# A change to a kernel

A Trainium2 kernel in raw Bass. Each change is traced through the code before it is run; then its result is given, and at the end why.

## The inputs

From the reference program:

~~~python
kernel_name = 'mk_pixart_resid_d2_seqx_r8_7837e1'
~~~

The reference program's inputs, by name, type and shape:

~~~text
x: float32 [16, 128, 128]
cond_1024: float32 [16, 128]
ctx_1024: float32 [16, 77, 128]
L0_xcond_attn1_wq: float32 [128, 1024]
L0_xcond_attn1_wk: float32 [128, 1024]
L0_xcond_attn1_wv: float32 [128, 1024]
L0_xcond_attn1_wo: float32 [1024, 128]
L0_xcond_attn1_bo: float32 [128]
L0_xcond_attn2_wq: float32 [128, 1024]
L0_xcond_attn2_wk: float32 [128, 1024]
L0_xcond_attn2_wv: float32 [128, 1024]
L0_xcond_attn2_wo: float32 [1024, 128]
L0_xcond_attn2_bo: float32 [128]
L0_xcond_ff_w1: float32 [128, 1024]
L0_xcond_ff_b1: float32 [1024]
L0_xcond_ff_w2: float32 [512, 128]
L0_xcond_ff_b2: float32 [128]
L0_xcond_norm1_w: float32 [128, 256]
L0_xcond_norm1_b: float32 [256]
L0_xcond_norm2_w: float32 [128, 256]
L0_xcond_norm2_b: float32 [256]
L0_xcond_norm3_w: float32 [128, 256]
L0_xcond_norm3_b: float32 [256]
L0_ffn_sg: float32 [352, 128]
L0_ffn_su: float32 [352, 128]
L0_ffn_sd: float32 [128, 352]
L0_ffn_rg: float32 [7, 352, 128]
L0_ffn_ru: float32 [7, 352, 128]
L0_ffn_rd: float32 [7, 128, 352]
L0_ffn_wr: float32 [7, 128]
L0_ffn_rb: float32 [7]
L1_xcond_q_mu: float32 [1, 1, 128]
L1_xcond_q_logsig: float32 [1, 1, 128]
L1_xcond_lnkv_g: float32 [128]
L1_xcond_lnkv_b: float32 [128]
L1_xcond_lnq_g: float32 [128]
L1_xcond_lnq_b: float32 [128]
L1_xcond_lnm_g: float32 [128]
L1_xcond_lnm_b: float32 [128]
L1_xcond_lnp_g: float32 [128]
L1_xcond_lnp_b: float32 [128]
L1_xcond_wk: float32 [128, 128]
L1_xcond_bk: float32 [128]
L1_xcond_wv: float32 [128, 128]
L1_xcond_bv: float32 [128]
L1_xcond_wq: float32 [128, 128]
L1_xcond_bq: float32 [128]
L1_xcond_wu: float32 [128, 128]
L1_xcond_bu: float32 [128]
L1_xcond_w1: float32 [128, 128]
L1_xcond_b1: float32 [128]
L1_xcond_w2: float32 [128, 128]
L1_xcond_b2: float32 [128]
L1_ffn_w_gate: float32 [128, 8]
L1_ffn_b_gate: float32 [8]
L1_ffn_W1: float32 [8, 128, 512]
L1_ffn_b1: float32 [8, 512]
L1_ffn_W2: float32 [8, 512, 128]
L1_ffn_b2: float32 [8, 128]
~~~

## The kernel

This version passes the check below. Parts that the changes do not touch are left out, as marked.

~~~python
from contextlib import ExitStack
import concourse.bass as bass
from concourse import mybir
F32 = mybir.dt.float32
I32 = mybir.dt.int32
ALU = mybir.AluOpType
ACT = mybir.ActivationFunctionType
X = mybir.AxisListType.X
P = 128
B = 16
D = 128
C = 77
H = 16
DH = 64
INNER = H * DH
NCH = INNER // P
QH = 4
FF = 512
EPS = 1e-5
TOK = B * P
EA, IA = 7, 352
CA = -(-IA // P)
EB, FB = 8, 512
# ... lines 24 to 29 left out
ROW = D + 2
NSLOT = 4
N_STEPS = 12
SCORE_STEP = (0, 1, 2, 3, 4, 5, 6, 7)
SUM_STEP = (1, 2, 3, 4, 5, 6, 7, 8)
TURN_STEP = (2, 3, 4, 5, 7, 8, 9, 10)
EXP_RING = 3
G2_HEADS = (range(0, 3), range(3, 6), range(6, 8), range(8, 11), range(11, 14), range(14, 16))
FILL = [
    (("h2T", "v2_0"), ("g2_5",)),
    (("a2_0", "a2_1"), ("a2_2", "wo2", "rank")),
    (("q1_1",), ("k1_0",)),
    (("k1_1", "a2_3"), ("q1_0",)),
# ... lines 43 to 56 stand in the diff
PROJ_USES = [(n, STREAM[n], "dve" if n in ON_DVE else "act") for parts in FILL for part in parts for n in part]
NBANK = 3
FIRST_TILES = 2
# ... lines 60 to 63 left out
PAD_PARTS = 8
RANK_AT = [last + 3 for _, last in PARTS["a"][:-1]]
SLOT_STEPS = {
# ... lines 67 to 112 left out
def slot_steps(*names):
    found = [(4 * (it + 1) + g + phase, name, it, g) for its, kinds in SLOT_STEPS.items() for name in names if name in kinds
             for it in its for g, phase in zip(ROUTING_AT.get(name, range(4)), kinds[name])]
    return [step[1:] for step in sorted(found)]
# ... lines 117 to 123 stand in the diff
    if name[:2] == "v2":
        return i in V2_BLOCK
    if name == "hT":
        return i in range(len(X_GROUPS))
    if name == "rank":
        return i in RANK_AT
# ... lines 130 to 136 stand in the diff
        for name, _, eng in PROJ_USES:
            if not present(i, name):
# ... lines 139 to 142 left out
            plan[i, name] = (bank, full, done[eng], last[bank])
            last[bank] = (eng, done[eng])
# ... lines 145 to 150 stand in the diff
    return {steps[n]: (*found[n], places.index(n)) for n in places}.get
def last_of(i, *kinds, first=False):
    return [n for n, _, _ in PROJ_USES if n[:2] in kinds and present(i, n)][0 if first else -1]
def is_iteration(i, n):
    return isinstance(i, int) and i == n
def at(i, count):
    return count(i)
def from_one(eng, sem, count):
    if not isinstance(count, int) or count >= 1:
        eng.wait_ge(sem, count)
# ... lines 161 to 165 left out
def program(nc, A, row_names, out):
    PLAN = proj_plan()
    with ExitStack() as ctx:
# ... lines 169 to 171 left out
        def sb1(name, *shape, dt=F32):
            return phase1.enter_context(nc.sbuf_tensor("sb_" + name, list(shape), dt))
        def sem(name):
            return ctx.enter_context(nc.semaphore(name))
        eye = sb("eye", P, P)
# ... lines 177 to 182 left out
        cols = sb("cols", P, 24 + EB * FB // P)
# ... lines 184 to 201 left out
        sent_a, att_or_sent = (sb(n, P, B * ROW) for n in ("sent", "att_or_sent"))
# ... lines 203 to 211 left out
        h1T = sb1("h1T", P, B, P)
        ctxT = sb1("ctxT", P, B * C)
        cond_t = sb1("cond_t", P, B)
        nw = sb1("norm_w", P, 3, 2 * D)
        ada = sb1("ada", P, 3, 2, B)
        watt = sb1("watt", P, 2, 4, INNER)
        w1 = sb1("ff_w1", P, 2 * FF)
        w2 = sb1("ff_w2", P, FF // P, D)
# ... lines 220 to 239 stand in the diff
        phase1.close()
        w2b = sb("w2b", P, EB, FB // P, D)
        b1_cols = cols[:, 24:24 + EB * FB // P].rearrange("p (e c) -> p e c", e=EB)
        b2b = sb("b2b", P, EB, D)
        up_w = sb("up_w", P, NSLOT, 2 * CA * P)
        S = sb("S", P, B, D)
# ... lines 246 to 266 left out
        bex = sb("bex", 1, NR)
        lgmax, nmax, esum, rsum, rcol, nbias = (sb(n, P, B) for n in ("lgmax", "nmax", "esum", "rsum", "rcol", "nbias"))
# ... lines 269 to 281 stand in the diff
            R[name] = rows[:, at_col:at_col + n]
            at_col += n
        wks, wvs, wqTs, wus, w1s, w2s = (slot_w[:, n, :] for n in range(6))
        lnkv_g, lnkv_b, lnq_g, lnq_b, lnm_g, lnm_b, bk, bq, sb1_, bv = (cols[:, 14 + n:15 + n] for n in range(10))
        bank = [ctx.enter_context(nc.psum_tensor(f"bank{n}", [P, 512], F32)) for n in range(8)]
        proj = bank[0:NBANK]
        def quads(t):
            return t[:, :].rearrange("p (h n) -> p h n", h=QH)
        score = [quads(t) for t in bank[3:5]]
        trans = [quads(t) for t in bank[5:7]]
# ... lines 292 to 298 stand in the diff
        pre_T = sem("pre_T")
        pre_act = sem("pre_act")
        proj_full = sem("proj_full")
        emptied = {"act": sem("proj_act"), "dve": sem("proj_dve")}
        score_done, max_done, sub_done, exp_done = (
            sem(n) for n in ("score_done", "max_done", "sub_done", "exp_done"))
        row_sum_done, rden_done, norm_done, T_done, probT_ready, pv_done, o_kept = (
            sem(n) for n in ("row_sum_done", "rden_done", "norm_done", "T_done", "probT_ready", "pv_done", "o_kept"))
        gelu_done = sem("gelu_done")
        ln_step, ln_root = ({s: sem(n + s) for s in ("B", "CA")} for n in ("ln_step", "ln_root"))
# ... lines 309 to 312 left out
        v2_stored, v2_in = sem("v2_stored"), [sem(f"v2_in{n}") for n in range(2)]
# ... lines 314 to 326 left out
        sh_T_done, sh_T_ready, sh_up_done, sh_act_done, sh_h_ready, sh_y_done, sh_added = (
            sem("sh_" + n) for n in ("T_done", "T_ready", "up_done", "act_done", "h_ready", "y_done", "added"))
# ... lines 329 to 333 left out
        var_ready, root_ready = ({k: sem(f"sl_{n}_{k}") for k in "qmo"} for n in ("var_ready", "root_ready"))
        shift_ready, z_normed = ({k: sem(f"sl_{n}_{k}") for k in "qm"} for n in ("shift_ready", "z_normed"))
        zT_done, zT_ready = ({k: sem(f"sl_{n}_{k}") for k in "qm"} for n in ("zT_done", "zT_ready"))
# ... lines 337 to 349 left out
        def tiles(g):
            return range(4 * g, 4 * g + 4)
# ... lines 352 to 357 stand in the diff
        N_SMALL = 4
        NORM_STEPS = 4
# ... lines 360 to 364 left out
        def _(sp):
# ... lines 366 to 370 left out
            sp.dma_start(eye[:, :], A["eye"]).then_inc(ld_small, 16)
            sp.dma_start(cols[:, :], A["cols"]).then_inc(ld_small, 16)
# ... lines 373 to 386 stand in the diff
            sp.dma_start(down[:, :, :, :], A["down"]).then_inc(ld_moe, 16)
            sp.dma_start(tri[:, :], A["tri"]).then_inc(ld_moe, 16)
            sp.dma_start(tok_ids[:, :, :], A["tok_ids"]).then_inc(ld_slot, 16)
            sp.dma_start(wgate[:, :], A["wgate"]).then_inc(ld_slot, 16)
# ... lines 391 to 417 stand in the diff
                         A["cond"].rearrange("b d -> (b d)").partition_broadcast(P)).then_inc(ld_cond, 16)
            def place(x, m):
# ... lines 420 to 462 left out
        def _(pe):
# ... lines 464 to 480 left out
            def use(i, name):
                bank, _, _, free = PLAN[i, name]
                if free is not None:
                    pe.wait_ge(emptied[free[0]], at(i, lambda j: PLAN[j, name][3][1]))
                return proj[bank]
            def qk_proj(i, name, w, src, half, n):
# ... lines 487 to 490 left out
                mm.then_inc(proj_full, 1)
            def v_proj(i, name, w, src, half, n):
                t = use(i, name)
                pe.matmul(t[0:n, :], src, w[:, half * 512:(half + 1) * 512],
# ... lines 495 to 504 stand in the diff
                    pe.wait_ge(sub_done, at(i, lambda t: units_before(t) + u))
                for h in range(QH):
                    for r in range(2):
                        p = slice(DH * r, DH * r + DH)
# ... lines 509 to 512 left out
            def cross_score(i, u, j):
                if not (units_before(i) + u < 2):
                    pe.wait_ge(sub_done, at(i, lambda t: units_before(t) + u - 1))
                first = C * ((i - 1) % 2)
                pe.matmul(score[u % 2][:, :, 0:C], h2T[:, :], g2[:, QH * j:QH * (j + 1), first:first + C],
                          start=True, stop=True).then_inc(score_done, 1)
            def wait_context(i, j):
                made = [(t, f"g2_{n}") for n, some in enumerate(G2_HEADS) if set(some) & set(range(QH * j, QH * (j + 1)))
# ... lines 521 to 543 stand in the diff
                pe.wait_ge(emptied[eng], at(i, lambda j: PLAN[j - ago, name][2]))
            def fill(i, name):
                half = int(name[-1]) if name[-1] in "01" and "_" in name else 0
                if STREAM[name] == "N" and i == -1:
                    pe.wait_ge(pre_act, 1)
                if STREAM[name] == "N" and i + 1 in [first for first, _ in X_GROUPS]:
# ... lines 550 to 561 stand in the diff
                        emptied_by(i, "a2_3")
                    b, t = i - i % 2, use(i, name)
                    for n, h in enumerate(G2_HEADS[int(name[-1])]):
                        mm = pe.matmul(t[:, n * 2 * C:(n + 1) * 2 * C], a2[:, h, :], ctxT[:, b * C:(b + 2) * C],
# ... lines 566 to 591 stand in the diff
                    pe.wait_ge(pre_dve, x_normed(i))
                    for b in range(first, last):
                        mm = pe.transpose(t[:, (b - first) * P:(b - first + 1) * P], z_all[:, b, :], eye[:, :])
                    mm.then_inc(proj_full, 1)
# ... lines 596 to 608 left out
                if name == "ffout":
# ... lines 610 to 613 left out
                    mm.then_inc(proj_full, 1)
# ... lines 615 to 619 left out
                if name == "logit":
                    t = use(i, name)
                    emptied_by(i, "zT")
                    pe.matmul(t[:, 0:EA], zT[:, :], wr[:, :], start=True, stop=True).then_inc(proj_full, 1)
# ... lines 624 to 632 left out
            def iteration(i, S):
                scored, turned = units(S, SCORE_STEP), units(S, TURN_STEP)
                for k in range(N_STEPS):
                    if scored(k) and scored(k)[0] == "A" and scored(k)[1] % 2 == 0:
                        _, j, u = scored(k)
# ... lines 638 to 640 left out
                    if scored(k) and scored(k)[0] == "B":
                        _, j, u = scored(k)
                        if j == 0:
                            emptied_by(i, "h2T")
                        wait_context(i, j)
                        cross_score(i, u, j)
                    for name in FILL[k][0]:
# ... lines 648 to 665 stand in the diff
            turns(1, 5)
            pe.wait_ge(pre_act, 5)
            iteration(0, streams(0))
# ... lines 669 to 679 left out
            def sh_down(g):
                pe.wait_ge(sh_h_ready, CA * (g + 1))
# ... lines 682 to 710 left out
            def turn_rows(x, q, u):
                m, r = NSLOT * q + u + 2, (u + 2) % NSLOT
                if exists(m, NBLK[x]):
                    pe.wait_ge(blk_in[r], 16 * (q + 1 + (u + 2) // NSLOT + IN_BEFORE[x][r]))
                    pe.transpose(bank[0][:, 0:P], blk_x[:, r, 0:D], eye[:, :]).then_inc(xT_done[x], 1)
# ... lines 716 to 841 left out
        def _(act):
            def turned(first, last):
                for g in range(first, last):
                    act.wait_ge(pre_T, g + 1)
                    if g >= 1:
                        ins = act.activation(ctxT[:, 4 * (g - 1) * C:4 * g * C].rearrange("p (n c) -> p n c", n=4),
                                             trans[g % 2][:, :, 0:C], ACT.Copy)
                    else:
                        for b in range(FIRST_TILES):
                            ins = act.activation(h1T[:, b, :], trans[g % 2][:, b, :], ACT.Identity,
                                                 bias=ada[:, 0, 1, b:b + 1], scale=ada[:, 0, 0, b:b + 1])
                    ins.then_inc(pre_act, 1)
            act.wait_ge(pre_dve, PRE_ADA)
            turned(0, 1)
            def empty(i, name, dst, src=None, **kw):
                bank = PLAN[i, name][0]
                act.wait_ge(proj_full, at(i, lambda j: PLAN[j, name][1]))
                act.activation(dst, src(proj[bank]), kw.pop("f", ACT.Copy), **kw).then_inc(emptied["act"], 1)
# ... lines 860 to 863 left out
            def modulated(i, name, dst, norm, b):
                empty(i, name, dst[:, :], lambda t: t[:, 0:P], f=ACT.Identity,
                      bias=ada[:, norm, 1, bass.ds(b, 1)], scale=ada[:, norm, 0, bass.ds(b, 1)])
            def fill(i, name):
                half = int(name[-1]) if "_" in name else 0
# ... lines 869 to 874 stand in the diff
                          lambda t: t[:, 0:len(some) * 2 * C].rearrange("p (c n) -> p c n", n=2 * C))
                if name[:2] in ("q1", "k1"):
                    empty(i, name, {"q1": q1T, "k1": k1T}[name[:2]][:, wide, :], lambda t: chunks(t, P))
                if name[:2] == "v1":
                    empty(i, name, v1[:, head8, :], lambda t: heads(t, P))
# ... lines 880 to 888 stand in the diff
                    for b in range(first, last):
                        ins = act.activation(h1T[:, b, :], proj[PLAN[i, name][0]][:, (b - first) * P:(b - first + 1) * P],
                                             ACT.Identity, bias=ada[:, 0, 1, b:b + 1], scale=ada[:, 0, 0, b:b + 1])
                    ins.then_inc(emptied["act"], 1)
# ... lines 893 to 898 left out
            def second_weights(part):
                tiles_ = slice(*PARTS["a"][part])
                act.wait_ge(exp_in["a"], part + 1)
                act.activation(wgt2[:, tiles_], top2[:, tiles_], ACT.Exp).then_inc(exp_out["a"], 1)
            def iteration(i, S):
                scored, turned = units(S, SCORE_STEP), units(S, TURN_STEP)
                for k in range(N_STEPS):
                    if k == AT["exp"] and i in RANK_AT:
                        second_weights(RANK_AT.index(i))
                    for name in FILL[k][0]:
                        if present(i, name) and name not in ON_DVE:
# ... lines 910 to 935 stand in the diff
            for i in range(1, B + 2):
                iteration(i, streams(i))
# ... lines 938 to 940 left out
            def sh_turned(g):
                act.wait_ge(sh_T_done, g + 1)
                act.activation(group_of(zsT, g), bank[0][:, :], ACT.Copy).then_inc(sh_T_ready, 1)
            sh_turned(0)
            second_weights(len(PARTS["a"]) - 1)
            for g in range(G):
                for c in range(CA):
                    w = min(P, IA - c * P)
                    act.wait_ge(sh_up_done, CA * g + c + 1)
# ... lines 950 to 953 left out
            def turned_rows(x, q, u, nblk):
                m = NSLOT * q + u + 2
                if exists(m, nblk):
                    act.wait_ge(xT_done[x], m + 1)
                    act.activation(blk_xT[:, u % 2, :], bank[0][:, 0:P], ACT.Copy).then_inc(xT_ready[x], 1)
            def step_a(q, u):
                n, v, here = NSLOT * q + u, 1 - u % 2, u % 2
                turned_rows("a", q, u, NR)
                if exists(n + 1, NR):
                    act.wait_ge(up_done["a"], n + 2)
                    act.activation(blk_act[:, v, 0:CA * P], bank[1 + v][:, 0:CA * P], ACT.Silu).then_inc(act_done["a"], 1)
            skewed(NR, step_a)
            act.wait_ge(ld_slot, 48)
            act.activation(es_b[:, :], R["q_logsig"], ACT.Exp).then_inc(exp_out["a"], 1)
# ... lines 968 to 991 left out
            def scaled(it, g, k, scale, bias):
                act.wait_ge(zT_done[k], nth("turn_" + k, it, g))
                act.activation(group_of(zsT, g), bank[2 * g][:, :], ACT.Identity, scale=scale, bias=bias).then_inc(zT_ready[k], 1)
            for step, it, g in slot_steps("norm_q", "scale_q", "exp", "shares", "norm_m", "scale_m", "gelu", "choice_exp"):
# ... lines 996 to 999 left out
                if step == "scale_q" and it == SLOT_ITERS:
                    act.wait_ge(zT_done["q"], nth("turn_q", it, g))
                    act.activation(group_of(zsT, g), bank[2 * g][:, :], ACT.Copy).then_inc(zT_ready["q"], 1)
# ... lines 1003 to 1017 left out
                if step == "gelu":
                    act.wait_ge(hid_done, nth("layer1", it, g))
                    act.activation(group_of(hid, g), bank[2 * g + 1][:, :], ACT.Gelu, bias=sb1_).then_inc(hid_ready, 1)
                if step == "choice_exp":
                    act.wait_ge(exp_in["b"], len(PARTS["b"]))
                    act.activation(hot1[:, 0:EB * B], hot2[:, 0:EB * B], ACT.Exp).then_inc(exp_out["b"], 1)
# ... lines 1024 to 1037 left out
        def _(dve):
# ... lines 1039 to 1061 left out
            def context_moments(g):
                if g == 0:
                    dve.wait_ge(pre_T, 5)
                some = range(4 * g, 4 * g + 4)
# ... lines 1066 to 1117 left out
            def filled(i, name):
                dve.wait_ge(proj_full, at(i, lambda j: PLAN[j, name][1]))
            def stand():
                dve.sem_inc(fence, 1)
            def variances(key, b, parts, between=None):
                stand()
                for n, src, _, _ in parts:
                    ins = dve.bn_stats(st[n][:, :], src)
                ins.then_inc(ln_step[key], 1)
                if between:
                    between()
                dve.wait_ge(ln_step[key], LN_STEPS * b + 1)
                stand()
                for n, _, _, _ in parts:
                    ins = dve.bn_aggr(mv[:, n, :], st[n][:, :])
                ins.then_inc(ln_step[key], 1)
                dve.wait_ge(ln_step[key], LN_STEPS * b + 2)
                stand()
                c = slice(parts[0][0], parts[-1][0] + 1)
                dve.tensor_scalar(rsq[:, 0, c], mv[:, c, 1], EPS, None, ALU.add).then_inc(ln_step[key], 1)
            def normed_parts(key, b, parts):
                dve.wait_ge(ln_root[key], b + 1)
                stand()
                for n, src, dst, ready in parts:
                    dve.tensor_scalar(dst[:, :], src, mv[:, n, 0:1], rstd[:, n:n + 1],
                                      ALU.subtract, ALU.mult).then_inc(ready, 1)
            def residual(i, name, dst, rest):
                filled(i, name)
                dve.tensor_tensor(dst, bank_of(i, name)[:, 0:D], rest, ALU.add).then_inc(emptied["dve"], 1)
                dve.wait_ge(emptied["dve"], at(i, lambda j: PLAN[j, name][2]))
            def tile(t, b):
                return t[:, bass.ds(b, 1), :].rearrange("p a d -> p (a d)")
            def softmax_in(i, s, u):
                n = P if s == "A" else C
                s_in = score[u % 2][:, :, 0:n]
                dve.wait_ge(score_done, at(i, lambda t: units_before(t) + u + 1))
                dve.tensor_reduce(smax[:, u % 2, :], s_in, X, ALU.max).then_inc(max_done, 1)
                dve.wait_ge(max_done, at(i, lambda t: units_before(t) + u + 1))
# ... lines 1156 to 1165 stand in the diff
                dve.reciprocal(rden[:, u % 2, :], row_sum[:, u % 2, :]).then_inc(rden_done, 1)
            rt_steps = {"a": 0, "b": 0}
            def routing(x, part):
# ... lines 1169 to 1201 left out
                if x == "a" and not final:
                    dve.wait_ge(emptied["dve"], PLAN[RANK_AT[part] - 2, "logit"][2])
# ... lines 1204 to 1224 left out
                else:
                    i = RANK_AT[part]
                    filled(i, "rank")
                    dve.tensor_copy(ranks[:, 0:2 * w], bank_of(i, "rank")[:, 0:2 * w]).then_inc(emptied["dve"], 1)
                    dve.wait_ge(emptied["dve"], PLAN[i, "rank"][2])
# ... lines 1230 to 1314 left out
            def iteration(i, S):
                scored, summed = units(S, SCORE_STEP), units(S, SUM_STEP)
                c = i - 2
                for k in range(N_STEPS):
# ... lines 1319 to 1325 stand in the diff
                        variances("B", c, [(2, xb[:, :], zB, z_ready["B"])])
                    if k == AT["wo2"] + 1 and "C" in S:
                        normed_parts("B", c, [(2, xb[:, :], zB, z_ready["B"])])
                    if k == AT["gate"] and "C" in S:
                        filled(i, "gate")
                        dve.tensor_tensor(gpre[:, :, :], bank_of(i, "gate")[:, :].rearrange("p (c n) -> p c n", c=4),
                                          cols[:, 10:14].unsqueeze(2).broadcast_to([P, 4, P]),
                                          ALU.add).then_inc(emptied["dve"], 1)
                    if k == AT["glu"] and "C" in S:
                        filled(i, "lin")
# ... lines 1336 to 1342 stand in the diff
                        if "A" in S:
                            if i == 0:
                                dve.wait_ge(rows_added, 1)
                            if i in [first for first, _ in X_GROUPS]:
                                dve.wait_ge(rows_added, 3 + 2 * [first for first, _ in X_GROUPS].index(i))
                            residual(i, "wo1", xa[:, :], tile(x0b, i))
                            parts += [(1, xa[:, :], zA, z_ready["A"])]
                        if "C" in S:
                            dve.wait_ge(xbx_ready, c + 1)
                            residual(i, "ffout", tile(x_sb, c), xbx[:, :])
# ... lines 1353 to 1362 stand in the diff
                                          ALU.add).then_inc(emptied["dve"], 1)
                    early_norms(i, k)
# ... lines 1365 to 1377 left out
            for g in range(G):
                from_one(dve, sh_y_done, g - 1)
                for c in range(CA):
                    w = min(P, IA - c * P)
                    dve.wait_ge(sh_act_done, CA * g + c + 1)
                    dve.tensor_tensor(sh_h[g % 2][0:w, c, :], bank[1 + CA + c][0:w, :], sh_act[0:w, c, :],
                                      ALU.mult).then_inc(sh_h_ready, 1)
# ... lines 1385 to 1388 left out
            def step_a(q, u):
# ... lines 1390 to 1393 left out
                if exists(n + 1, NR):
                    dve.wait_ge(act_done["a"], n + 2)
                    dve.tensor_tensor(blk_h[:, v, 0:CA * P], bank[3 + v][:, 0:CA * P], blk_act[:, v, 0:CA * P],
                                      ALU.mult).then_inc(h_ready["a"], 1)
# ... lines 1398 to 1414 left out
            def measured(g, src, k):
# ... lines 1416 to 1424 left out
                dve.scalar_tensor_tensor(rsq_all[:, 0, c], mv_all[:, c, 1], 1.0, eps[:, c], ALU.mult, ALU.add).then_inc(var_ready[k], 1)
            def shifted_by(it, g, k):
# ... lines 1427 to 1429 left out
                dve.scalar_tensor_tensor(nbias[:, c], mv_all[:, c, 0], -1.0, rstd_all[:, c], ALU.mult, ALU.mult).then_inc(
# ... lines 1431 to 1433 left out
            for step, it, g in slot_steps("add", "measure_q", "shift_q", "max", "share_sum", "updated", "measure_m", "shift_m",
# ... lines 1435 to 1475 left out
                if step == "centre":
                    scale = es_b[:, :] if it < 0 else R["lnp_g"]
# ... lines 1478 to 1512 left out
        def _(pool):
# ... lines 1514 to 1551 left out
            def early_scatter(i, k):
                for part, rank_at in enumerate(RANK_AT):
# ... lines 1554 to 1558 left out
                    if (i, k) == (rank_at + 2, SCATTER_FROM):
                        pool.wait_ge(zeroed, 32 * PAD_PARTS)
# ... lines 1561 to 1565 left out
                        scatter_one("a", n % 2, first + n // 2)
            def iteration(i, S):
# ... lines 1568 to 1576 stand in the diff
                    if "C" in S and k == AT["wo2"]:
                        norm_root("B", i - 2, 2, 3)
                    if k == AT["sums"] and S & set("AC"):
                        norm_root("CA", i, 0 if "C" in S else 1, 2 if "A" in S else 1)
                    if "C" in S and k == AT["wo2"] + 1:
                        pool.wait_ge(emptied["dve"], at(i, lambda j: PLAN[j, "wo2"][2]))
                        if i == 2:
                            pool.wait_ge(rows_added, 2)
                        if i - 2 in [first for first, _ in X_GROUPS]:
                            pool.wait_ge(rows_added, 4 + 2 * [first for first, _ in X_GROUPS].index(i - 2))
# ... lines 1587 to 1589 left out
                if "A" in S:
                    pool.wait_ge(emptied["dve"], at(i, lambda j: PLAN[j, "wo1"][2]))
# ... lines 1592 to 1601 left out
            pool.wait_ge(ld_rows, 48)
# ... lines 1603 to 1642 left out
                ins = pool.tensor_tensor(group(cb2, g), group(cb2, g), R["b2"].unsqueeze(1).broadcast_to([P, 4, D]), ALU.add)
# ... lines 1644 to 1665 left out
def layout(I):
    import numpy as np
    arr = {
# ... lines 1669 to 1676 stand in the diff
    }
    col_list = [I[f"L0_xcond_norm{n}_b"].reshape(2, D) for n in (1, 2, 3)]
    col_list += [I["L0_xcond_ff_b1"].reshape(2 * FF // P, P)]
# ... lines 1680 to 1698 left out
    for x, n, first in (("a", NREG["a"] * P, 2 * TOK), ("b", NREG["b"] * P, TOK)):
# ... lines 1700 to 1718 left out
~~~

## The check

Each version is built for the chip and then run in the instruction-level simulator with its race detector on. The run must end, and the outputs must be finite and agree with the reference within bounds. A version can fail by a data race, a semaphore race, a deadlock, NaN or inf, wrong values, a read of memory that it has not written, or a refusal by the build. The simulator fills memory that was never written with NaN and refuses most reads of bytes that still belong to an earlier tile.

## Change 1, to the kernel above

~~~diff
--- before.py
+++ after.py
@@ -43,14 +43,17 @@
     (("h3T", "v2_1"), ("g2_4",)),
     (("g2_0", "g2_1", "g2_3"), ("gate",)),
     (("lin",), ()),
-    (("v1_1",), ()),
-    (("wo1",), ("g2_2", "ffout")),
-    ((), ("hT",)),
-    ((), ("v1_0", "zT")),
-    (("logit",), ()),
+    (("v1_1",), ("b2_0",)),
+    (("wo1", "b2_1"), ("g2_2", "ffout")),
+    (("v2_2",), ("hT", "b2_2")),
+    (("b2_3",), ("v2_3",)),
+    (("zT", "v1_0"), ("logit",)),
 ]
+CHUNKS = -(-H * C // P)
+HEAD_END = [QH * C * (j + 1) // P if j + 1 < QH else CHUNKS for j in range(QH)]
+UNIT_CHUNKS = [range(HEAD_END[j - 1] if j else 0, HEAD_END[j]) for j in range(QH)]
 AT = {"wo2": 2, "gate": 5, "gelu": 6, "glu": 6, "sums": 9, "logit": 10, "exp": 5, "rank": 2}
-STREAM = {n: s for s, names in (("A", "wo1"), ("B", "a2_0 a2_1 a2_2 a2_3 g2_0 g2_1 g2_2 g2_3 g2_4 g2_5 h2T v2_0 v2_1"),
+STREAM = {n: s for s, names in (("A", "wo1"), ("B", "a2_0 a2_1 a2_2 a2_3 b2_0 b2_1 b2_2 b2_3 g2_0 g2_1 g2_2 g2_3 g2_4 g2_5 h2T v2_0 v2_1 v2_2 v2_3"),
                                 ("C", "wo2 h3T gate lin ffout zT logit"),
                                 ("X", "hT rank"), ("N", "q1_0 q1_1 k1_0 k1_1 v1_0 v1_1")) for n in names.split()}
 ON_DVE = ("gate", "lin", "ffout", "logit", "wo1", "wo2", "rank")
@@ -117,7 +120,7 @@
 def streams(i):
     return {s for s, b in (("A", i), ("B", i - 1), ("C", i - 2), ("N", i + 1)) if 0 <= b < B}
 def present(i, name):
-    if name[:2] == "a2":
+    if name[:2] in ("a2", "b2"):
         return i == 0
     if name[:2] == "g2":
         return i in range(B) and i % 2 == int(name[-1]) // 3
@@ -130,7 +133,15 @@
     return STREAM[name] in streams(i)
 def v2_blocks(b):
     return -(-C * (b + 1) // P)
-V2_BLOCK = {i: v2_blocks(i) - 1 for i in range(B) if v2_blocks(i) > v2_blocks(i - 1)}
+V2_BLOCK = {i + 1: v2_blocks(i) - 1 for i in range(B) if v2_blocks(i) > v2_blocks(i - 1)}
+def v2_pieces(n):
+    found, last = [], min(P * (n + 1), B * C)
+    for b in range(P * n // C, -(-last // C)):
+        first, end = max(P * n, C * b), min(last, C * (b + 1))
+        found.append((b, first - C * b, end - C * b, first - P * n, end - P * n))
+    return found
+def v2_stores(n):
+    return 2 * sum(len(v2_pieces(m)) for m in range(n))
 def proj_plan():
     full, done, last, plan = 0, {"act": 0, "dve": 0}, [None] * NBANK, {}
     for i in range(-1, B + 2):
@@ -145,6 +156,8 @@
     return plan
 def units_before(i):
     return sum(QH * (("A" in streams(j)) + ("B" in streams(j))) for j in range(-1, i))
+def pairs_before(i):
+    return sum(QH // 2 for j in range(-1, i) if "A" in streams(j))
 def units(S, steps):
     found = [(s, j) for s in "AB" for j in range(QH)]
     places = [n for n, (s, _) in enumerate(found) if s in S]
@@ -220,20 +233,21 @@
         q1T, k1T = (sb1(n, P, NCH, P) for n in ("q1T", "k1T"))
         g2 = sb1("g2", P, H, 2 * C)
         v1 = sb1("v1", P, H, DH)
-        v2 = sb1("v2", C, 2, H, DH)
+        v2 = sb1("v2", P, 2, CHUNKS, D)
         v2_rows = sb1("v2_rows", P, INNER)
         shifted = sb1("shifted", P, 2, QH, P)
         expd = sb1("expd", P, EXP_RING, QH, P)
+        expd2 = sb1("expd2", P, H, C)
         probT = sb1("probT", P, 2, QH, P)
+        probT2 = sb1("probT2", P, CHUNKS, P)
         smax = sb1("smax", P, 2, QH)
         row_sum = sb1("row_sum", P, 2, QH)
         rden = sb1("rden", P, 2, QH)
-        oT = {s: sb1("oT" + s, P, NCH, P) for s in "AB"}
+        oT = sb1("oT", P, NCH, P)
         xa, xb, xbx = (sb1(n, P, D) for n in ("xa", "xb", "xbx"))
         zA, zB, zC = (sb1("z" + s, P, D) for s in "ABC")
         h2T, h3T, zT = (sb1(n, P, P) for n in ("h2T", "h3T", "zT"))
         gpre = sb1("gpre", P, FF // P, P)
-        gact = sb1("gact", P, FF // P, P)
         glu = sb1("glu", P, FF // P, P)
         st = [sb1(f"st{n}", P, 6) for n in range(3)]
         mv, rsq, rstd = sb1("mv", P, 3, 2), sb1("rsq", P, 3, 3), sb1("rstd", P, 3)
@@ -269,13 +283,14 @@
         rows_a = nc.dram_tensor("rows_a", (NREG["a"] * P, ROW), F32, kind="Internal").ap()
         rows_b = nc.dram_tensor("rows_b", (NREG["b"] * P, ROW), F32, kind="Internal").ap()
         back_a = nc.dram_tensor("back_a", (2 * TOK + NREG["a"] * P, D), F32, kind="Internal").ap()
-        v2_all = nc.dram_tensor("v2_all", (B * C, INNER), F32, kind="Internal").ap()
+        v2_all = nc.dram_tensor("v2_all", (B * H * C, D), F32, kind="Internal").ap()
         back_b = nc.dram_tensor("back_b", (TOK + NREG["b"] * P, D), F32, kind="Internal").ap()
-        wq, wk = (watt[:, 0, j, :] for j in range(2))
-        wv = [watt[:, a, 2, :] for a in range(2)]
+        wq, wk, wv = (watt[:, 0, j, :] for j in range(3))
         qk2_w = g2[:, :, :].rearrange("p h n -> p (h n)")[:, 0:2 * NCH * P].rearrange("p (j c n) -> p j c n", j=2, c=NCH)
         a2 = watt[:, 1, 0:2, :].rearrange("p j (h n) -> p (j h) n", n=P)
-        wo = [watt[:, a, 3, :].rearrange("p (c n) -> p c n", c=NCH) for a in range(2)]
+        wo = watt[:, 0, 3, :].rearrange("p (c n) -> p c n", c=NCH)
+        b2 = watt[:, 1, 2:4, :].rearrange("p j n -> p (j n)")
+        vo2_w = sent_a[:, 0:2 * NCH * P].rearrange("p (j c n) -> p j c n", j=2, c=NCH)
         R = {}
         at_col = 0
         for name, n in row_names:
@@ -292,7 +307,7 @@
         pvo = quads(bank[7])
         ld_x, ld_small, ld_att1, ld_att2, ld_ff, ld_ctx = (
             sem(n) for n in ("ld_x", "ld_small", "ld_att1", "ld_att2", "ld_ff", "ld_ctx"))
-        ld_wo2 = sem("ld_wo2")
+        ld_vo2 = sem("ld_vo2")
         ld_x_first, ld_rows, rows_added = sem("ld_x_first"), sem("ld_rows"), sem("rows_added")
         pre_dve = sem("pre_dve")
         pre_ada = sem("pre_ada")
@@ -352,6 +367,8 @@
         NBLK = {"a": NR, "b": NB}
         N_EXP, PICKS = {"a": EA, "b": EB}, {"a": 2, "b": 1}
         IN_BEFORE = {"a": [0] * NSLOT, "b": [len(range(u, NR, NSLOT)) for u in range(NSLOT)]}
+        def exp_of(i, s, j):
+            return expd[:, (QH * i + j) % EXP_RING, :, :] if s == "A" else expd2[:, QH * j:QH * (j + 1), :]
         def first_phase_over(eng):
             eng.wait_ge(emptied["dve"], PLAN[B + 1, "logit"][2])
             eng.wait_ge(z_kept, B + 1)
@@ -373,14 +390,14 @@
             for j in range(3):
                 sp.dma_start(watt[:, 0, j, :], A["att_w"][j]).then_inc(ld_att1, 16)
             sp.dma_start(ctx_n[:, :, :], A["ctx"].rearrange("b c d -> c b d")).then_inc(ld_ctx, 16)
-            sp.dma_start(wv[1], A["att_w"][3]).then_inc(ld_att2, 16)
             for j in range(2):
                 sp.dma_start(qk2_w[:, j, :, :], A["att2_qk"][j].rearrange("(c p) n -> p c n", p=P)).then_inc(ld_att2, 16)
             sp.dma_start(rows[:, :], A["rows"].partition_broadcast(P)).then_inc(ld_rows, 16)
-            sp.dma_start(wo[0], A["att_wo"][0].rearrange("(c p) n -> p c n", p=P)).then_inc(ld_rows, 16)
+            sp.dma_start(wo, A["att_wo"][0].rearrange("(c p) n -> p c n", p=P)).then_inc(ld_rows, 16)
             sp.dma_start(wr[:, :], A["wr_t"]).then_inc(ld_rows, 16)
             load_x(FIRST_TILES, B, ld_x)
-            sp.dma_start(wo[1], A["att_wo"][1].rearrange("(c p) n -> p c n", p=P)).then_inc(ld_wo2, 16)
+            for j, w in enumerate((A["att2_v"], A["att_wo"][1])):
+                sp.dma_start(vo2_w[:, j, :, :], w.rearrange("(c p) n -> p c n", p=P)).then_inc(ld_vo2, 16)
             sp.dma_start(w1[:, :], A["ff_w1"]).then_inc(ld_ff, 16)
             sp.dma_start(w2[:, :, :], A["ff_w2"].rearrange("(c p) n -> p c n", p=P)).then_inc(ld_ff, 16)
             sp.dma_start(gate_up[:, :], A["gate_up"][EA]).then_inc(ld_moe, 16)
@@ -391,27 +408,33 @@
             sp.dma_start(slot_w[:, :, :], A["slot_w"].rearrange("n p d -> p n d")).then_inc(ld_slot, 16)
             def store_values(i):
                 n = V2_BLOCK[i]
-                last = min(P, B * C - P * n)
-                sp.wait_ge(emptied["act"], max(PLAN[i, "v2_0"][2], PLAN[i, "v2_1"][2]))
-                sp.dma_start(v2_all[P * n:P * n + last, :], v2_rows[0:last, :]).then_inc(v2_stored, 16)
+                by_batch = v2_all.rearrange("(b h k) d -> b k h d", h=H, k=C)
+                for half in range(2):
+                    sp.wait_ge(emptied["act"], max(PLAN[i, f"v2_{2 * half + j}"][2] for j in range(2)))
+                    for b, k0, k1, p0, p1 in v2_pieces(n):
+                        sp.dma_start(by_batch[b, k0:k1, 8 * half:8 * half + 8, :],
+                                     v2_rows[p0:p1, :].rearrange("p (h d) -> p h d", h=8)).then_inc(v2_stored, 16)
             def load_values(b):
-                sp.wait_ge(v2_stored, 16 * v2_blocks(b))
+                sp.wait_ge(v2_stored, 16 * v2_stores(v2_blocks(b)))
                 if b >= 2:
-                    sp.wait_ge(pv_done, units_before(b) // 2)
-                sp.dma_start(v2[:, b % 2, :, :].rearrange("c h d -> c (h d)"),
-                             v2_all[C * b:C * (b + 1), :]).then_inc(v2_in[b % 2], 16)
+                    sp.wait_ge(proj_full, PLAN[b, "wo2"][1])
+                whole, first = CHUNKS - 1, H * C * b
+                sp.dma_start(v2[:, b % 2, 0:whole, :],
+                             v2_all[first:first + whole * P, :].rearrange("(c p) d -> p c d", p=P)).then_inc(v2_in[b % 2], 16)
+                sp.dma_start(v2[0:H * C - whole * P, b % 2, whole, :],
+                             v2_all[first + whole * P:first + H * C, :]).then_inc(v2_in[b % 2], 16)
             def values(i):
                 if i in V2_BLOCK:
                     store_values(i)
-                load_values(i)
+                load_values(i - 1)
             def empty_rows(n):
                 for t, pad, x in ((rows_a, A["pad_a"], "a"), (rows_b, A["pad_b"], "b")):
                     each = -(-NREG[x] // PAD_PARTS)
                     part = slice(P * each * n, P * min(each * (n + 1), NREG[x]))
                     sp.dma_start(*(v[part, :].rearrange("(p n) d -> p (n d)", p=P) for v in (t, pad))).then_inc(zeroed, 16)
-            for i in range(B):
+            for i in range(1, B + 1):
                 values(i)
-                if 1 <= i <= PAD_PARTS:
+                if i <= PAD_PARTS:
                     empty_rows(i - 1)
             first_phase_over(sp)
             sp.dma_start(cb2[:, :, :].rearrange("p b d -> p (b d)"),
@@ -495,10 +518,16 @@
                           start=True, stop=True).then_inc(proj_full, 1)
             def turn(i, name, src):
                 pe.transpose(use(i, name)[:, 0:P], src[:, :], eye[:, :]).then_inc(proj_full, 1)
-            def o_proj(i, name, s, w):
+            def o_proj(i, name):
                 t = use(i, name)
                 for c in range(NCH):
-                    mm = pe.matmul(t[:, 0:D], oT[s][:, c, :], w[:, c, :], start=(c == 0), stop=(c == NCH - 1))
+                    mm = pe.matmul(t[:, 0:D], oT[:, c, :], wo[:, c, :], start=(c == 0), stop=(c == NCH - 1))
+                mm.then_inc(proj_full, 1)
+            def cross_out(i, name):
+                t = use(i, name)
+                for c in range(CHUNKS):
+                    k = min(P, H * C - P * c)
+                    mm = pe.matmul(t[:, 0:D], probT2[0:k, c, :], v2[0:k, i % 2, c, :], start=(c == 0), stop=(c == CHUNKS - 1))
                 mm.then_inc(proj_full, 1)
             def score_pair(i, u, j):
                 if not (units_before(i) + u < 2):
@@ -521,23 +550,26 @@
                         for t in (i - 1, i) if present(t, f"g2_{n}") and (t < i or n >= 3)]
                 if made:
                     pe.wait_ge(emptied["act"], max(PLAN[use_][2] for use_ in made))
-            def prob_turn(i, u, s):
-                n = P if s == "A" else C
+            def prob_turn(i, u, s, j):
                 pe.wait_ge(norm_done, at(i, lambda t: units_before(t) + u + 1))
                 if not (units_before(i) + u < 2):
                     pe.wait_ge(probT_ready, at(i, lambda t: units_before(t) + u - 1))
-                for h in range(QH):
-                    mm = pe.transpose(trans[u % 2][0:n, h, :], expd[:, (units_before(i) + u) % EXP_RING, h, 0:n], eye[:, :])
+                if s == "A":
+                    for h in range(QH):
+                        mm = pe.transpose(trans[u % 2][:, h, :], expd[:, (QH * i + j) % EXP_RING, h, :], eye[:, :])
+                else:
+                    for n, c in enumerate(UNIT_CHUNKS[j]):
+                        k = min(P, H * C - P * c)
+                        mm = pe.transpose(trans[u % 2][0:k, n, :],
+                                          expd2[:, :, :].rearrange("p h c -> p (h c)")[:, P * c:P * c + k], eye[:, :])
                 mm.then_inc(T_done, 1)
-            def pv_pair(i, u, s, j):
-                n, v = (P, v1) if s == "A" else (C, v2[:, (i - 1) % 2, :, :])
+            def pv_pair(i, u, j):
                 pe.wait_ge(probT_ready, at(i, lambda t: units_before(t) + u + 1))
-                if not (units_before(i) + u < 2):
-                    pe.wait_ge(o_kept, at(i, lambda t: (units_before(t) + u - 1) // 2))
+                from_one(pe, o_kept, pairs_before(i) + j // 2)
                 for h in range(QH):
                     for r in range(2):
-                        mm = pe.matmul(pvo[DH * r:DH * r + DH, h, :], v[:, 8 * (j // 2) + 2 * h + r, :],
-                                       probT[0:n, (u - 1 + r) % 2, h, :], start=True, stop=True)
+                        mm = pe.matmul(pvo[DH * r:DH * r + DH, h, :], v1[:, 8 * (j // 2) + 2 * h + r, :],
+                                       probT[:, (u - 1 + r) % 2, h, :], start=True, stop=True)
                 mm.then_inc(pv_done, 1)
             def emptied_by(i, name, ago=0):
                 eng = [e for n, _, e in PROJ_USES if n == name][0]
@@ -550,12 +582,20 @@
                     emptied_by([first for first, _ in X_GROUPS].index(i + 1), "hT")
                 if name.startswith("a2"):
                     if name == "a2_0":
-                        pe.wait_ge(ld_att2, 48)
+                        pe.wait_ge(ld_att2, 32)
                     t, j = use(i, name), int(name[-1])
                     p = slice(DH * (j % 2), DH * (j % 2) + DH)
                     for h in range(QH):
                         c = 4 * (j // 2) + h
                         mm = pe.matmul(t[:, h * P:(h + 1) * P], qk2_w[p, 1, c, :], qk2_w[p, 0, c, :], start=True, stop=True)
+                    mm.then_inc(proj_full, 1)
+                if name.startswith("b2"):
+                    if name == "b2_0":
+                        pe.wait_ge(ld_vo2, 32)
+                    t, j = use(i, name), int(name[-1])
+                    for h in range(QH):
+                        c, p = (QH * j + h) // 2, slice(DH * (h % 2), DH * (h % 2) + DH)
+                        mm = pe.matmul(t[:, h * P:(h + 1) * P], vo2_w[p, 0, c, :], vo2_w[p, 1, c, :], start=True, stop=True)
                     mm.then_inc(proj_full, 1)
                 if name.startswith("g2"):
                     if i == 0:
@@ -566,26 +606,25 @@
                                        start=True, stop=True)
                     mm.then_inc(proj_full, 1)
                 if name.startswith("v2"):
-                    if i == 0:
-                        pe.wait_ge(ld_att2, 48)
+                    if i == 1:
+                        emptied_by(0, "b2_3")
                     rows_ = slice(P * V2_BLOCK[i], min(P * V2_BLOCK[i] + P, B * C))
-                    v_proj(i, name, wv[1], ctxT[:, rows_], half, rows_.stop - rows_.start)
+                    v_proj(i, name, b2, ctxT[:, rows_], int(name[-1]), rows_.stop - rows_.start)
                 if name.startswith("q1"):
                     qk_proj(i, name, wq, h1T[:, i + 1, :], half, P)
                 if name.startswith("k1"):
                     qk_proj(i, name, wk, h1T[:, i + 1, :], half, P)
                 if name.startswith("v1"):
-                    v_proj(i, name, wv[0], h1T[:, i + 1, :], half, P)
+                    v_proj(i, name, wv, h1T[:, i + 1, :], half, P)
                 if name == "wo1":
                     if i == 0:
                         pe.wait_ge(ld_rows, 48)
-                    pe.wait_ge(o_kept, at(i, lambda t: units_before(t) // 2 + QH // 2))
-                    o_proj(i, name, "A", wo[0])
+                    pe.wait_ge(o_kept, pairs_before(i) + QH // 2)
+                    o_proj(i, name)
                 if name == "wo2":
-                    pe.wait_ge(o_kept, at(i, lambda t: units_before(t) // 2))
-                    if is_iteration(i, 2):
-                        pe.wait_ge(ld_wo2, 16)
-                    o_proj(i, name, "B", wo[1])
+                    pe.wait_ge(probT_ready, units_before(i))
+                    pe.wait_ge(v2_in[i % 2], 32 * (i // 2))
+                    cross_out(i, name)
                 if name == "hT":
                     first, last = X_GROUPS[i]
                     t = use(i, name)
@@ -648,18 +687,15 @@
                         if present(i, name):
                             fill(i, name)
                     if turned(k):
-                        prob_turn(i, turned(k)[2], turned(k)[0])
+                        prob_turn(i, turned(k)[2], turned(k)[0], turned(k)[1])
                     for name in FILL[k][1]:
                         if present(i, name):
                             fill(i, name)
-                    if turned(k) and turned(k)[1] % 2:
-                        s, j, u = turned(k)
+                    if turned(k) and turned(k)[0] == "A" and turned(k)[1] % 2:
+                        _, j, u = turned(k)
                         if j == 1:
-                            if s == "A":
-                                emptied_by(i, last_of(i - 1, "v1"), 1)
-                            else:
-                                pe.wait_ge(v2_in[(i - 1) % 2], 16 * ((i - 1) // 2 + 1))
-                        pv_pair(i, u, s, j)
+                            emptied_by(i, last_of(i - 1, "v1"), 1)
+                        pv_pair(i, u, j)
             pe.wait_ge(ld_att1, 48)
             iteration(-1, streams(-1))
             pe.wait_ge(ld_ctx, 16)
@@ -869,6 +905,9 @@
                 wide, head8 = slice(4 * half, 4 * half + 4), slice(8 * half, 8 * half + 8)
                 if name[:2] == "a2":
                     empty(i, name, a2[:, QH * half:QH * (half + 1), :], lambda t: chunks(t, P))
+                if name[:2] == "b2":
+                    j = int(name[-1])
+                    empty(i, name, b2[:, j * 512:(j + 1) * 512], lambda t: t[:, :])
                 if name[:2] == "g2":
                     some = G2_HEADS[half]
                     empty(i, name, g2[:, some[0]:some[-1] + 1, :],
@@ -880,9 +919,11 @@
                 if name[:2] == "v2":
                     n = V2_BLOCK[i]
                     last = min(P, B * C - P * n)
-                    if n and name == last_of(i, "v2", first=True):
-                        act.wait_ge(v2_stored, 16 * n)
-                    empty(i, name, v2_rows[0:last, half * 512:(half + 1) * 512], lambda t: t[0:last, :])
+                    if name == "v2_0":
+                        from_one(act, v2_stored, 16 * v2_stores(n))
+                    if name == "v2_2":
+                        act.wait_ge(v2_stored, 16 * (v2_stores(n) + len(v2_pieces(n))))
+                    empty(i, name, v2_rows[0:last, half % 2 * 512:(half % 2 + 1) * 512], lambda t: t[0:last, :])
                 if name == "hT":
                     first, last = X_GROUPS[i]
                     act.wait_ge(proj_full, PLAN[i, name][1])
@@ -910,26 +951,32 @@
                             fill(i, name)
                     if k == AT["gelu"] and "C" in S:
                         act.wait_ge(emptied["dve"], at(i, lambda j: PLAN[j, "gate"][2]))
-                        act.activation(gact[:, :, :], gpre[:, :, :], ACT.Gelu).then_inc(gelu_done, 1)
+                        act.activation(gpre[:, :, :], gpre[:, :, :], ACT.Gelu).then_inc(gelu_done, 1)
                     if turned(k):
-                        s, _, u = turned(k)
-                        n = P if s == "A" else C
+                        s, j, u = turned(k)
                         act.wait_ge(T_done, at(i, lambda t: units_before(t) + u + 1))
-                        act.activation(probT[0:n, u % 2, :, :], trans[u % 2][0:n, :, :], ACT.Copy).then_inc(probT_ready, 1)
+                        if s == "A":
+                            act.activation(probT[:, u % 2, :, :], trans[u % 2][:, :, :], ACT.Copy).then_inc(probT_ready, 1)
+                        else:
+                            some = UNIT_CHUNKS[j]
+                            act.activation(probT2[:, some[0]:some[-1] + 1, :], trans[u % 2][:, 0:len(some), :],
+                                           ACT.Copy).then_inc(probT_ready, 1)
                     if scored(k):
-                        s, _, u = scored(k)
+                        s, j, u = scored(k)
                         n = P if s == "A" else C
                         act.wait_ge(sub_done, at(i, lambda t: units_before(t) + u + 1))
-                        from_one(act, T_done, units_before(i) + u + 1 - EXP_RING)
-                        act.activation(expd[:, (units_before(i) + u) % EXP_RING, :, 0:n], shifted[:, u % 2, :, 0:n], ACT.Exp,
-                                       scale=DH ** -0.5).then_inc(exp_done, 1)
+                        if s == "A":
+                            from_one(act, T_done, units_before(i - (j < EXP_RING)) + (j - EXP_RING) % QH + 1 if QH * i + j >= EXP_RING else 0)
+                        elif j == 0:
+                            from_one(act, T_done, units_before(i))
+                        act.activation(exp_of(i, s, j), shifted[:, u % 2, :, 0:n], ACT.Exp, scale=DH ** -0.5).then_inc(exp_done, 1)
                     for name in FILL[k][1]:
                         if present(i, name) and name not in ON_DVE:
                             fill(i, name)
-                    if turned(k) and turned(k)[1] % 2:
-                        s, j, u = turned(k)
-                        act.wait_ge(pv_done, at(i, lambda t: (units_before(t) + u + 1) // 2))
-                        act.activation(oT[s][:, 4 * (j // 2):4 * (j // 2) + 4, :], pvo[:, :, :], ACT.Copy).then_inc(o_kept, 1)
+                    if turned(k) and turned(k)[0] == "A" and turned(k)[1] % 2:
+                        _, j, u = turned(k)
+                        act.wait_ge(pv_done, pairs_before(i) + j // 2 + 1)
+                        act.activation(oT[:, 4 * (j // 2):4 * (j // 2) + 4, :], pvo[:, :, :], ACT.Copy).then_inc(o_kept, 1)
             iteration(-1, streams(-1))
             turned(1, 5)
             iteration(0, streams(0))
@@ -1156,10 +1203,9 @@
                 from_one(dve, exp_done, units_before(i) + u - 1)
                 dve.tensor_tensor(shifted[:, u % 2, :, 0:n], s_in, smax[:, u % 2, :].unsqueeze(2).broadcast_to([P, QH, n]),
                                   ALU.subtract).then_inc(sub_done, 1)
-            def softmax_sums(i, s, u):
-                n = P if s == "A" else C
+            def softmax_sums(i, s, j, u):
                 dve.wait_ge(exp_done, at(i, lambda t: units_before(t) + u + 1))
-                dve.tensor_reduce(row_sum[:, u % 2, :], expd[:, (units_before(i) + u) % EXP_RING, :, 0:n], X, ALU.add).then_inc(row_sum_done, 1)
+                dve.tensor_reduce(row_sum[:, u % 2, :], exp_of(i, s, j), X, ALU.add).then_inc(row_sum_done, 1)
                 dve.wait_ge(row_sum_done, at(i, lambda t: units_before(t) + u + 1))
                 if not (units_before(i) + u < 2):
                     dve.wait_ge(norm_done, at(i, lambda t: units_before(t) + u - 1))
@@ -1319,7 +1365,7 @@
                     if scored(k):
                         softmax_in(i, scored(k)[0], scored(k)[2])
                     if summed(k) and k != AT["sums"]:
-                        softmax_sums(i, summed(k)[0], summed(k)[2])
+                        softmax_sums(i, *summed(k))
                     if k == AT["wo2"] and "C" in S:
                         dve.wait_ge(xab_ready, c + 1)
                         residual(i, "wo2", xb[:, :], tile(x0b, c))
@@ -1336,7 +1382,7 @@
                         dve.wait_ge(gelu_done, c + 1)
                         for n in range(FF // P):
                             ins = dve.scalar_tensor_tensor(glu[:, n, :], bank_of(i, "lin")[:, n * P:(n + 1) * P],
-                                                           cols[:, 6 + n:7 + n], gact[:, n, :], ALU.add, ALU.mult)
+                                                           cols[:, 6 + n:7 + n], gpre[:, n, :], ALU.add, ALU.mult)
                         ins.then_inc(emptied["dve"], 1)
                     if k == AT["sums"]:
                         parts = []
@@ -1353,10 +1399,10 @@
                             dve.wait_ge(z_kept, c + 1)
                             parts = [(0, tile(x_sb, c), zC, z_ready["C"])] + parts
                         if parts:
-                            variances("CA", i, parts, lambda: softmax_sums(i, summed(k)[0], summed(k)[2]) if summed(k) else None)
+                            variances("CA", i, parts, lambda: softmax_sums(i, *summed(k)) if summed(k) else None)
                             normed_parts("CA", i, parts)
                         elif summed(k):
-                            softmax_sums(i, summed(k)[0], summed(k)[2])
+                            softmax_sums(i, *summed(k))
                     if k == AT["logit"] and "C" in S:
                         filled(i, "logit")
                         dve.tensor_tensor(tile(logits, c)[:, 0:EA], bank_of(i, "logit")[:, 0:EA], R["rb"],
@@ -1568,9 +1614,9 @@
                 summed = units(S, SUM_STEP)
                 for k in range(N_STEPS):
                     if summed(k):
-                        s, _, u = summed(k)
+                        s, j, u = summed(k)
                         n = P if s == "A" else C
-                        e = expd[:, (units_before(i) + u) % EXP_RING, :, 0:n]
+                        e = exp_of(i, s, j)
                         pool.wait_ge(rden_done, at(i, lambda t: units_before(t) + u + 1))
                         pool.tensor_tensor(e, e, rden[:, u % 2, :].unsqueeze(2).broadcast_to([P, QH, n]),
                                            ALU.mult).then_inc(norm_done, 1)
@@ -1669,8 +1715,9 @@
         "x": I["x"], "ctx": I["ctx_1024"], "cond_t": I["cond_1024"].T,
         "norm_w": np.stack([I[f"L0_xcond_norm{n}_w"] for n in (1, 2, 3)]),
         "eye": np.eye(P, dtype=np.float32),
-        "att_w": np.stack([I[f"L0_xcond_attn{n}"] for n in ("1_wq", "1_wk", "1_wv", "2_wv")]),
+        "att_w": np.stack([I[f"L0_xcond_attn{n}"] for n in ("1_wq", "1_wk", "1_wv")]),
         "att2_qk": np.stack([I[f"L0_xcond_attn2_w{j}"].T for j in "qk"]),
+        "att2_v": I["L0_xcond_attn2_wv"].T,
         "att_wo": np.stack([I[f"L0_xcond_attn{a}_wo"] for a in (1, 2)]),
         "ff_w1": I["L0_xcond_ff_w1"], "ff_w2": I["L0_xcond_ff_w2"],
         "wr_t": I["L0_ffn_wr"].T,
~~~

### Trace

1. The diff, in order.
- `FILL` gains `b2_0..3`, `v2_2`, `v2_3`; `zT`, `v1_0` and `logit` move to step 11. `CHUNKS`, `HEAD_END`, `UNIT_CHUNKS` are new.
- `V2_BLOCK` shifts one iteration later; `v2_pieces`, `v2_stores`, `pairs_before` are new.
- SBUF: `v2` becomes [P,2,CHUNKS,D]; `expd2` and `probT2` are added; `oT` becomes single; `gact` goes. `b2` lies in `watt[:,1,2:4]`, `vo2_w` in `sent_a`.
- SP: loads `att2_v` and the second `att_wo` on `ld_vo2`. Values go to `v2_all` as (b h k) rows of D and return chunked.
- PE: `cross_out`, chunked `prob_turn`, `pv_pair` for A only, the `b2` fill, and new `wo1`/`wo2` waits.
- Act: empties `b2` and `v2`, copies to `probT2`, takes new `T_done`/`pv_done` waits, runs Gelu in place.
- DVE and Pool: `exp_of` replaces the ring slice.
- `layout`: `att_w` drops to three matrices; `att2_v` is new.

2. Chunk arithmetic. H*C = 1232, so `CHUNKS` = 10. `HEAD_END` = 2, 4, 7, 10, so the units hold chunks 0-1, 2-3, 4-6, 7-9. Chunk ends are 256, 512, 896 and 1232, against normalised columns 308, 616, 924 and 1232. No unit transposes a column that is not normalised yet. The last chunk has k = 80. The activation also copies rows 80-127 of that bank slot, but those hold earlier full A transposes, and `cross_out` reads only `0:k`.

3. Is the `expd` ring safe? For A, j=0, the wait is `units_before(i-1) + 2`. Slot (4i)%3 was last held by 4(i-1)+1, which is A unit j=1 of the previous iteration, count 2. For j=3 the wait is `units_before(i)+1`, unit 0 of this iteration. i=0 with j<3 gives 0 and skips. For B, j=0 waits for `T_done` at `units_before(i)`, so every earlier read of `expd2` is over. Both cases hold.

4. Pair counts. `pairs_before(i)` = 2i for i up to 16. At i=5, j=1, PE asks `o_kept >= 10`, and Act asks `pv_done >= 11` before the copy. At j=3 they ask 11 and 12. The Act wait at j=1 also guards `probT` before unit 2 rewrites it. `oT` is read by `wo1` at PE step 8; Act rewrites it after the next iteration's `pv_done`. The Trainium skill's TensorE page has matmuls start and complete in program order, so that read is over.

5. `probT2` reuse. `cross_out` runs in step 1 of iteration i, after `pe.wait_ge(probT_ready, units_before(i))`, which covers all four B units of batch i-2. Act rewrites it from step 7 after `T_done` of a transpose issued later on PE. Ordered.

6. `v2` buffers. Iteration i reads `v2[:, i % 2]`, batch i-2, after `v2_in >= 32*(i//2)`. For i=2 that is 32, two DMAs of batch 0; for i=17 it is 256, eight loads of two. Loading batch b>=2 waits for `PLAN[b, "wo2"][1]`, the last reader of that half. No other increment can fill these waits.

7. `v2_stored` and `v2_rows`. At i=1 block 0 has pieces for batches 0 and 1, so four stores and 64 counts. Act before `v2_2` waits for 16*(0+2) = 32; second-half stores are not issued until `v2_2` and `v2_3` are emptied, so both first-half stores must be in. `load_values(0)` waits for 64, everything issued. The last block, n=9, has 80 rows. The counts agree.

8. Fill order and deadlock. PE and Act walk `FILL` in the same order. DVE waits for `logit` at its step 10, after its step 9 has made `zC`; PE reaches `logit` at step 11 after `zT`. PE needs nothing of DVE beyond that point. No cycle appears in printed lines. In-place Gelu on `gpre` is bracketed by `emptied["dve"]` and `gelu_done`.

9. Space. Per partition: `v2` +2048, `expd2` +4928, `probT2` +5120, `oT` -4096, `gact` -2048, net +5952 bytes. Much of the allocation is left out, so no total can be formed. `vo2_w` needs 2048 floats and `sent_a` has 16*130 = 2080.

10. Does head order agree between probabilities and values? The score side is unchanged. `a2_j` uses `p = slice(DH * (j % 2), ...)` and `c = 4 * (j // 2) + h`, so position 4j+h of `a2` is head 2c + j%2 = 8*(j//2) + 2h + j%2. Act stores it at `a2[:, QH * half:QH * (half + 1), :]`, without permuting. `g2` copies position to position, and `cross_score` reads `QH*j:QH*(j+1)`. Positions 0-3 are heads 0, 2, 4, 6; positions 4-7 are heads 1, 3, 5, 7; 8-11 are 8, 10, 12, 14. The removed `pv_pair` code matched this: it took head `8 * (j // 2) + 2 * h + r`, with r selecting the even or odd unit's probabilities.

11. The value side. `b2_j` uses `c, p = (QH * j + h) // 2, slice(DH * (h % 2), ...)`. For j=0, h=1 that is c=0, p=64..127, head 1. Position 4j+h therefore holds natural head 4j+h. `v2_rows` is stored with `8 * half:8 * half + 8` in that same order, and row (b h k) of `v2_all` keeps it.

12. Does anything reorder between? `exp_of` for B is `expd2[:, QH * j:QH * (j + 1), :]`, in score position order. `prob_turn` flattens `p h c -> p (h c)`. `cross_out` pairs row 128c+p of `probT2` with the same row of `v2`. `layout` gives `att2_v` as a plain transpose and `att_wo` as a plain stack. Nothing permutes. So position 1 multiplies head 2's probabilities by head 1's value-output product; position 4 pairs head 1 with head 4. Of 16 positions only 0, 5, 10 and 15 agree (5 is head 3, so even 5 fails; see the next step).

13. Correction by hand: position 5 is j=1, h=1, head 3, a mismatch. Position 7 is head 7, a match; position 8 is head 8, a match; position 10 is head 12, a mismatch; position 15 is head 15, a match. The matches are 0, 7, 8 and 15; twelve heads are crossed.

14. A second trait of `b2`: consecutive matmuls alternate operand partitions 0-63 and 64-127 while writing one bank. The PSUM page of the Trainium skill warns that writes from different row tiles into the same bank and quadrant can collide. `a2` keeps one row half per bank. Both `b2` writers are on one queue and touch disjoint columns; whether the simulator reports this is not shown.

15. Weighing. The head mismatch is certain on every schedule, for every batch, and gives finite but wrong cross-attention output that feeds residuals and expert routing. The row-tile overlap could be reported earlier as a bank conflict, but that is less sure. Semaphores and lifetimes held wherever printed. The forecast is wrong values, found in the output comparison.

Verdict before the run: it gives wrong values (chance of passing: 4 in 100).

### Result

The version failed with a data race.

~~~text
PsumBankConflict: PSUM bank conflict (core 0): PE WRITE(bank0) and the earlier PE WRITE(bank0) both use PSUM bank 0, partitions 0-31, and nothing orders them: the earlier instruction is PE instruction #130 and engine PE is only synchronized with PE instructions through #120. PSUM collision: two Tensor Engine matmuls from different row tiles (stationary operands at SBUF partitions 0 and 64, tiling mode 64x128) write the same PSUM bank quadrant (partitions 0-127 and 0-127) without ordering. The PE array runs different row tiles of one tiling mode concurrently; on trn2 this is NRT error 1004 (PSUM_COLLISION) at 4 or more fp32 columns per matmul and silently wrong sums at 1-2 columns.
Prior Instruction I-1875 :  PE Matmult wait:S[proj_act]>=15 out=[dt.float32@bank0_set:[[512, 128], [1, 128]]] in=[dt.float32@sb_sent_set+1024:[[2080, 64], [1, 128]], dt.float32@sb_sent_set:[[2080, 64], [1, 128]]] start_tensor_calc=True stop_tensor_calc=True tile_size=(64, 128) tile_position=(0, 0) 
Current Instruction I-1876 :  PE Matmult out=[dt.float32@bank0_set+128:[[512, 128], [1, 128]]] in=[dt.float32@sb_sent_set+134144:[[2080, 64], [1, 128]], dt.float32@sb_sent_set+133120:[[2080, 64], [1, 128]]] start_tensor_calc=True stop_tensor_calc=True tile_size=(64, 128) tile_position=(64, 0) 
~~~

## Trying a fix

Step 14 found it: matmuls I-1875 and I-1876 are `b2_0` with h=0 and h=1, reading `vo2_w` at partitions 0 and 64 into bank0, unordered. A repair can keep one row half per `b2` bank; indexing by `a2`'s rule supplies that and also cures the crossed heads of steps 10 to 13.

~~~diff
--- before.py
+++ after.py
@@ -595,5 +595,5 @@
                     t, j = use(i, name), int(name[-1])
                     for h in range(QH):
-                        c, p = (QH * j + h) // 2, slice(DH * (h % 2), DH * (h % 2) + DH)
+                        c, p = 4 * (j // 2) + h, slice(DH * (j % 2), DH * (j % 2) + DH)
                         mm = pe.matmul(t[:, h * P:(h + 1) * P], vo2_w[p, 0, c, :], vo2_w[p, 1, c, :], start=True, stop=True)
                     mm.then_inc(proj_full, 1)
~~~

Each `b2_j` now stays in the row half given by `j % 2`, and a reused bank is entered only after `emptied`. Position 4j+h becomes head 8*(j//2)+2h+j%2 for values and probabilities alike. No count, tile or byte changes. What remains is a second fault hidden so far, above all in left-out uses of `sent_a` beside `vo2_w`, or rounding that moves a routing choice. The printed semaphore counts agree, so a pass is likely. Chance of passing: 84 in 100.

The patched version passed the check.

The run confirms that the one replaced line cures the row-tile fault, though it was not run on a chip. It adds no wait and keeps every part of the change; the overlap given up is that of the row tiles inside one bank, which was the fault. The crossed heads were mended by the same line, so no run shows their effect. The printed code shows no other place to mend.

## Why change 1 failed

The deciding rule is in the Trainium skill's PSUM page: TensorE writes from different row tiles of one tiling mode may not meet in one bank and quadrant at the same time. Queue order and disjoint columns do not lift it: the two reported matmuls have both. Before the change the value projection contracted over all 128 partitions, and `a2` takes `p` from `j % 2` before its `h` loop, so its four matmuls share one row tile.

The second fault follows a plainer rule: the two sides of a contraction need one order of heads. Scores follow `a2`, with head 8*(j//2)+2h+j%2 at position 4j+h, so `b2` has to follow it too.

A chip would be harmed by the first fault: the same page measures error 1004 at four or more fp32 columns, and each matmul here has 128.

The trace in hindsight. Step 14 found the place but left it undecided: "Both `b2` writers are on one queue and touch disjoint columns; whether the simulator reports this is not shown." It counted as possible protection two things that the reported pair has and that do not order row tiles. Step 15 then called the overlap "less sure", although the two matmuls stand back to back on every schedule and come before any comparison of outputs.

Steps 10 to 13 describe a second fault that the code bears out. The matches are positions 0, 7, 8 and 15, so twelve heads are crossed; the list in step 12 was wrong and step 13 mends it. Wrong values from it are likely, but the first fault stopped the run before any comparison. The patched version has neither fault.

Step 1 has a small slip that decides nothing: `logit` stood in step 11 before the change and only moves to the second part of that step, while `zT` and `v1_0` come from step 10.

To carry over. When new matmuls contract over 64 or fewer partitions, list for each PSUM bank the start partition of the stationary operand of every matmul that writes it; two row tiles of one tiling mode in one bank and quadrant with nothing to order them can collide, even from one queue and at disjoint columns.
